# A change to a kernel

A Trainium2 kernel in raw Bass. Each change is traced through the code before it is run; then its result is given, and at the end why.

## The inputs

From the reference program:

~~~python
kernel_name = 'mk_gnn_resnorm_d4_gnn_r8_5fb842'
~~~

The reference program's inputs, by name, type and shape:

~~~text
x: float32 [12500, 64]
src: int32 [200000]
dst: int32 [200000]
edge_attr_16: float32 [200000, 16]
edge_attr_2: float32 [200000, 2]
L0_gnn_W_fc: float32 [64, 64]
L0_gnn_W_attn: float32 [1, 386]
L0_gnn_W_edge: float32 [2, 2]
L0_gnn_W_e2n: float32 [64, 2]
L0_gnn_W_m1: float32 [64, 64]
L0_gnn_W_m2: float32 [64, 64]
L2_gnn_W_att1: float32 [144, 144]
L2_gnn_b_att1: float32 [144]
L2_gnn_W_att2: float32 [1, 144]
L2_gnn_b_att2: float32 [1]
L2_gnn_W_lin: float32 [64, 64]
L2_gnn_b_lin: float32 [64]
L2_gnn_W_ih: float32 [192, 64]
L2_gnn_b_ih: float32 [192]
L2_gnn_W_hh: float32 [192, 64]
L2_gnn_b_hh: float32 [192]
L3_gnn_W: float32 [1, 128]
L3_gnn_b: float32 [1]
~~~

## The kernel

This version passes the check below. Parts that the changes do not touch are left out, as marked.

~~~python
from contextlib import ExitStack
import concourse.bass as bass
from concourse import mybir
F32 = mybir.dt.float32
BF16 = mybir.dt.bfloat16
I32 = mybir.dt.int32
ALU = mybir.AluOpType
ACT = mybir.ActivationFunctionType
AX = mybir.AxisListType.X
P = 128
NODES, D = 12500, 64
EDGES = 200000
NB = -(-NODES // P)
LASTN = NODES - (NB - 1) * P
EP, EK = 125, 1600
# ... lines 16 to 18 left out
W = 1568
NQ = P * W
# ... lines 21 to 24 left out
RING = 8
HC = 16
HSTEPS = EK // HC
# ... lines 28 to 31 left out
RE = E16 + 2
H1 = 2 * D + E16
K3 = 3
TW = D + 2
# ... lines 36 to 43 left out
class Stage:
    def __init__(self, sem, k, base=0):
        self.sem, self.k, self.base = sem, k, base
    def done(self, s):
        return self.sem, (s + 1) * self.k + self.base
    def part(self, s, j):
        return self.sem, s * self.k + j + self.base
class Chain:
    def __init__(self, sem):
        self.sem, self.n = sem, 0
# ... lines 54 to 82 left out
def build(nc, A, out):
    V, PE, AC, GP = nc.vector, nc.tensor, nc.scalar, nc.gpsimd
    with ExitStack() as top:
        def sbt(ctx, name, shape, dt=F32):
            return ctx.enter_context(nc.sbuf_tensor(name, shape, dt))
        def sem(name):
            return top.enter_context(nc.semaphore(name))
        shared = {}
        def again(name, k, n):
            if name not in shared:
                shared[name] = [sem(name), 0]
            st = Stage(shared[name][0], k, shared[name][1])
            shared[name][1] += k * n
            return st
        def dram(name, shape, dt=F32):
            return nc.dram_tensor(name, shape, dt).ap()
        sid = dram("sid", (N2,), I32)
        dsrc = dram("dsrc", (N2,), I32)
        node = {k: dram(f"node_{k}", (1 + N2,)) for k in "ds"}
        e_sorted = [dram(f"e_sorted{i}", (N2,)) for i in range(E2)]
        rec_s = dram("rec_s", (NQ, RE))
# ... lines 104 to 106 left out
        TWL = [TW, D, D, TW]
        table = [dram(f"table{l}", (NB * P, w)) for l, w in enumerate(TWL)]
# ... lines 109 to 114 left out
        marks = sbt(top, "marks", [P, 4, W])
        same = {k: marks[:, i, :] for i, k in enumerate("ds")}
        carry = {k: marks[:, 2 + i, :] for i, k in enumerate("ds")}
        base = sbt(top, "base", [P, W])
        node0 = {k: sbt(top, f"node0_{k}", [P, 1], I32) for k in "ds"}
        first_end = {k: sbt(top, f"first_end_{k}", [P, 1], I32) for k in "ds"}
        through = {k: sbt(top, f"through_{k}", [P, 1]) for k in "ds"}
        seed_at = {k: sbt(top, f"seed_at_{k}", [P, NB], I32) for k in "ds"}
        end_at = {k: sbt(top, f"end_at_{k}", [P, NB], I32) for k in "ds"}
# ... lines 124 to 128 left out
        e2_d = e2_raw[:, 0:E2 * W].rearrange("p (e k) -> p e k", e=E2)
# ... lines 130 to 136 left out
        padded = sem("padded")
        late_ids = sbt(top, "late_ids", [P, 64], I32)
        ALONE_EACH = 32
        alone_ids = sbt(top, "alone_ids", [P, ALONE_EACH], I32)
        late_rows = sbt(top, "late_rows", [P, 64, RE])
        zeros = late_rows[:].rearrange("p c w -> p (c w)")[:, 0:W // 2]
# ... lines 143 to 145 left out
        CHUNK = 14
        work = sbt(layer0, "work", [P, 2 * CHUNK * 2 * D])
        now, prior = work[:, 0:W], work[:, W:2 * W]
        powers = work[:].rearrange("p (v b t f) -> p v b t f", v=2, b=CHUNK, t=2)
        before = sbt(layer0, "before", [P, P])
# ... lines 151 to 154 left out
        spot_i = sbt(layer0, "spot_i", [P, 2, NB], I32)
# ... lines 156 to 165 left out
        keys = {k: sbt(setup, f"key_{k}", [EP, EK], I32) for k in "ds"}
        eid = sbt(setup, "eid", [EP, EK], I32)
        sign_i = sbt(setup, "sign_i", [P, 8], I32)
        sign = sbt(setup, "sign", [P, 8])
        area = sbt(setup, "area", [P, 2 * NB * D])
        part_of = lambda at, n: area[:, at:at + n]
        key = [part_of(i * TC, TC) for i in range(2)]
        load_e = [part_of((2 + E2 * i) * TC, E2 * TC).rearrange("p (e c) -> p e c", e=E2) for i in range(2)]
        swap = banks[:, 2 * 512:4 * 512].bitcast(I32)
        sorting = {}
        for k in "sd":
            sorting[k] = dict(stage=sem(f"stage_{k}"), flipped=sem(f"flipped_{k}"), kept=sem(f"kept_{k}"))
        def in_rows(j):
            return j >= FREE
        def moves():
            at, out_ = "rows", []
            for n, (k, j) in enumerate(merge_stages()):
                want = "columns" if in_rows(j) else "rows"
                if want != at:
                    out_.append((n, want, k))
                at = want
            return out_
        MOVES = {n: (i, want, k) for i, (n, want, k) in enumerate(moves())}
        def sort_layout():
            side, plan = 0, []
            n_ops = 0
            for n, (k, j) in enumerate(merge_stages()):
                entry = dict(n=n, k=k, j=j, signs=None, move=None)
# ... lines 194 to 250 left out
        IN_MOVE = dict(s=2, d=4)
        BARE_MOVES = 2
        LAST_MOVE = max(MOVES)
        def steps_between():
            table, i = {}, 0
            for n in sorted(MOVES):
                if MOVES[n][0] >= BARE_MOVES:
                    table["s", n - 1] = range(i, i + IN_MOVE["s"])
# ... lines 259 to 261 left out
            rest, past = 2 * HSTEPS - i - IN_MOVE["d"] * len(MOVES), 0
            for n in range(LAST_MOVE):
                if n + 1 in MOVES:
                    table["d", n] = range(i, i + IN_MOVE["d"])
                else:
                    past += 1
                    upto = rest * past // len(gaps)
                    table["d", n] = range(i, i + upto - rest * (past - 1) // len(gaps))
                i = table["d", n].stop
            return table, begun
        STEPS_AT, BEGUN = steps_between()
# ... lines 273 to 359 left out
        def sort_scalar(act, o, loads):
            s = sorting[o]
            used = 0
            for e in PLAN:
                n, k, j = e["n"], e["k"], e["j"]
                if e["move"] is not None:
                    i, want, side, ops = e["move"]
                    for w, to in enumerate([key[1 - side]] + ([loads[1 - e["load_from"]][:, w, :] for w in range(E2)]
                                                              if loads else [])):
                        for q in range(4):
# ... lines 370 to 375 left out
                            if w == 0 and want == "rows" and k < LEVELS:
# ... lines 377 to 395 left out
        ready = {k: sem(f"ready_{k}") for k in "ds"}
# ... lines 397 to 409 left out
        def setup_sync(sp):
            for k, a in (("s", "src"), ("d", "dst")):
                sp.dma_start(keys[k][:], A[a].rearrange("(p k) -> p k", p=EP)).then_inc(loaded, 16)
            weights_sync(sp)
            sp.dma_start(x_t, A["x_t"]).then_inc(w_loaded, 16)
            sp.dma_start(e2_all, A["e2"].rearrange("(p k) e -> p k e", p=EP)).then_inc(e2_in, 16)
            sp.dma_start(X[:, 0:NB - 1, :],
                         A["x"][0:(NB - 1) * P, :].rearrange("(b p) f -> p b f", p=P)).then_inc(x_loaded, 16)
            sp.wait_ge(padded, 1)
            sp.dma_start(X[0:LASTN, NB - 1, :], A["x"][(NB - 1) * P:, :]).then_inc(x_loaded, 16)
            sp.wait_ge(consts.sem, 1)
            z64 = seeds64[0:NQ, :].rearrange("(p c) f -> p (c f)", p=P)
            for i in range(2 * D):
                sp.dma_start(z64[:, i * (W // 2):(i + 1) * (W // 2)], zeros).then_inc(zeroed, 16)
            z1 = seeds1[0:NQ, :].rearrange("(p c) f -> p (c f)", p=P)
            for i in range(2):
                sp.dma_start(z1[:, i * (W // 2):(i + 1) * (W // 2)], zeros[:, 0:W // 2]).then_inc(zeroed, 16)
# ... lines 427 to 430 left out
            for k in "ds":
                sp.dma_start(node[k][None, 0:1], sign[0:1, 7:8]).then_inc(zeroed, 16)
            sp.wait_ge(zs["kept"].sem, Z_GROUPS)
            sp.dma_start(table[0].rearrange("(b p) w -> p b w", p=P), Z).then_inc(stored, 16)
# ... lines 435 to 437 left out
        def signs_vector(dve):
            link = lambda ins: make.link(dve, ins)
            V.memset(X[:, NB - 1, :], 0.0).then_inc(padded, 1)
# ... lines 441 to 447 left out
        def keys_s_vector(dve):
            link = lambda ins: make.link(dve, ins)
            a, b = key[0][0:EP, 0:EK].bitcast(I32), key[1][0:EP, 0:EK].bitcast(I32)
            link(V.memset(key[0][:].bitcast(I32), PAD_S))
# ... lines 452 to 457 left out
        def decode_s_vector(dve):
            link = lambda ins: make.link(dve, ins)
            a, b = key[SORTED][:].bitcast(I32), key[1 - SORTED][:].bitcast(I32)
            link(V.tensor_scalar(b, a, 31, -2147483648, ALU.arith_shift_right, ALU.bitwise_or))
            link(V.tensor_tensor(a, a, b, ALU.bitwise_xor))
            V.tensor_scalar(to_order(load_e[0][:, 0, :].bitcast(I32)), in_order(a), (1 << EID_BITS) - 1, None,
# ... lines 464 to 468 left out
        def store_s_scalar(act):
            act.wait_ge(ready["s"], 1)
            act.dma_start(sid.rearrange("(p c) -> p c", p=P),
                          load_e[0][:, 0, :].bitcast(I32)).then_inc(sorted_out["s"], 16)
            act.wait_ge(ready["s"], 2)
            act.dma_start(node["s"][1:].rearrange("(p c) -> p c", p=P), load_e[0][:, 1, :]).then_inc(sorted_out["s"], 16)
            act.wait_ge(sorted_out["s"], 32)
        sorted_out = {k: sem(f"sorted_out_{k}") for k in "ds"}
        flags_in = {k: sem(f"flags_in_{k}") for k in "ds"}
        cleared = make
        seeded = {}
        def seeds_of(l):
            if l not in seeded:
                seeded[l] = again("seeded", 16, NB + 1)
            return seeded[l]
        def scatter_seeds(l, k, blocks):
            to, val = (seeds64, lambda b: X[:, b, :]) if l == 2 else (seeds1, lambda b: near_seed[:, b:b + 1])
            for b in blocks:
                GP.indirect_dma_start(to, bass.IndirectOffsetOnAxis(seed_at[k][:, b:b + 1], 0), val(b),
                                      None).then_inc(seeds_of(l).sem, 16)
        G16 = 8
        LATE_AT = ((0, 22), (22, 14), (36, 16), (52, 12))
        LATE = sum(n for _, n in LATE_AT)
        ESTEPS = (W - LATE) // G16
        late_ids_in, late_in, late_saved = sem("late_ids_in"), sem("late_in"), sem("late_saved")
        def take_late(pool, part):
            a, n = LATE_AT[part]
            pool.wait_ge(late_ids_in, 16)
            for c in range(a, a + n):
                GP.indirect_dma_start(late_rows[:, c, :], None, A["rec16"],
                                      bass.IndirectOffsetOnAxis(late_ids[:, c:c + 1], 0)).then_inc(late_in, 16)
        def save_late(sp):
            sp.wait_ge(late_in, 16 * LATE)
            sp.dma_start(rec_s.rearrange("(p c) w -> p c w", p=P)[:, W - LATE:, :], late_rows[:]).then_inc(late_saved, 16)
            sp.wait_ge(late_saved, 16)
        taking = ExitStack()
        e_ids = base[:].bitcast(I32)
        e_rows = sbt(taking, "e_rows", [P, RING, G16, RE])
        E_SAVE = 4
        ESAVES = ESTEPS // E_SAVE
        per_half = lambda name, k: [again(f"{name}{h}", k, (ESAVES + 1 - h) // 2) for h in range(2)]
        e_ids_in = sem("e_ids_in")
        e_rows_in, e_saved = per_half("rows_in", 16 * G16 * E_SAVE), per_half("saved", 16)
        SEEDS_AT = 3 * ESTEPS // 4
        seated = sem("seated")
        def take_gpsimd(pool):
            pool.wait_ge(e_ids_in, 16)
            def one(s, r, u):
                if u % E_SAVE == 0 and later(s, RING):
                    pool.wait_ge(*e_saved[u // E_SAVE].done(r - 1))
                paced = BEGUN + s * (2 * HSTEPS - BEGUN) // ESTEPS
                pool.wait_ge(*hist["ds"[paced // HSTEPS]]["hot"].done(paced % HSTEPS))
                if s == SEEDS_AT:
                    pool.wait_ge(seated, 1)
                    scatter_seeds(0, "d", range(NB))
                for g in range(G16):
                    GP.indirect_dma_start(e_rows[:, u, g, :], None, A["rec16"],
                                          bass.IndirectOffsetOnAxis(e_ids[:, s * G16 + g:s * G16 + g + 1], 0)
                                          ).then_inc(e_rows_in[u // E_SAVE].sem, 16)
            in_turn(ESTEPS, RING, [(0, one)])
        def take_sync(sp):
            ids = sid[0:NQ].rearrange("(p c) -> p c", p=P)
            sp.dma_start(e_ids, ids).then_inc(e_ids_in, 16)
            sp.dma_start(late_ids[:], ids[:, W - LATE:]).then_inc(late_ids_in, 16)
            to = rec_s.rearrange("(p c) w -> p c w", p=P)
            def save(i, r, h):
                sp.wait_ge(*e_rows_in[h].done(r))
                n = E_SAVE * G16
                sp.dma_start(to[:, i * n:(i + 1) * n, :], e_rows[:, E_SAVE * h:E_SAVE * (h + 1), :, :]
                             ).then_inc(e_saved[h].sem, 16)
            in_turn(ESAVES, 2, [(0, save)])
            for h in range(2):
                sp.wait_ge(*e_saved[h].done((ESAVES + 1 - h) // 2 - 1))
        nodes0 = ExitStack()
        digit = {k: work[0:EP, i * EK:(i + 1) * EK].bitcast(BF16).rearrange("p (j c) -> p j c", j=2)
                 for i, k in enumerate("ds")}
        digit_i = eid
        count_j = sbt(nodes0, "count_j", [P, P, HC], BF16)
        chain = make
        link0 = lambda dve, ins: chain.link(dve, ins)
        iotas = sem("iotas")
        def iotas_gpsimd(pool):
            GP.iota(count_j[:], [[1, P], [0, HC]], base=0, channel_multiplier=0,
                    allow_small_or_imprecise_dtypes=True).then_inc(iotas, 1)
            GP.iota(node_no[:], [[P, NB]], base=0, channel_multiplier=1,
                    allow_small_or_imprecise_dtypes=True).then_inc(iotas, 1)
            GP.iota(p_no[:], [[0, 1]], base=0, channel_multiplier=W,
                    allow_small_or_imprecise_dtypes=True).then_inc(iotas, 1)
        def flags_sync(sp, k):
            if k == "s":
                sp.wait_ge(flags_free, 1)
            sp.dma_start(now, node[k][1:1 + NQ].rearrange("(p c) -> p c", p=P)).then_inc(flags_in[k], 16)
            sp.dma_start(prior, node[k][0:NQ].rearrange("(p c) -> p c", p=P)).then_inc(flags_in[k], 16)
        flags_free = sem("flags_free")
        def flags_vector(dve, k):
# ... lines 564 to 568 left out
            link(V.tensor_tensor_scan(now[:], same[k][:], ones[:, 0:1].to_broadcast([P, W]), 1.0, ALU.mult, ALU.mult))
            link(V.tensor_reduce(stat[:, 0:1], now[:], AX, ALU.add))
            link(V.tensor_scalar(through[k][:], stat[:, 0:1], float(W), None, ALU.is_equal))
# ... lines 572 to 575 left out
        def keys_d_vector(dve):
            link = lambda ins: make.link(dve, ins)
            a, b = key[0][0:EP, 0:EK].bitcast(I32), key[1][0:EP, 0:EK].bitcast(I32)
            link(V.memset(key[0][:].bitcast(I32), PAD_D))
# ... lines 580 to 588 left out
        def decode_d_vector(dve):
            link = lambda ins: make.link(dve, ins)
            a, b = key[SORTED][:].bitcast(I32), key[1 - SORTED][:].bitcast(I32)
# ... lines 592 to 597 left out
        def store_d_scalar(act):
            act.wait_ge(ready["d"], 1)
            act.dma_start(dsrc.rearrange("(p c) -> p c", p=P),
                          key[1 - SORTED][:].bitcast(I32)).then_inc(sorted_out["d"], 16)
# ... lines 602 to 615 left out
        hist = {k: dict(hot=again("hist_hot", 2, HSTEPS), summed=again("hist_sum", 1, HSTEPS)) for k in "ds"}
# ... lines 617 to 622 left out
        def hist_vector(dve):
            def one(i):
                k, s = "ds"[i // HSTEPS], i % HSTEPS
                h, summed = hist[k]["hot"], hist[k]["summed"]
                if i >= HOTS:
                    dve.wait_ge(*(summed.done(s - HOTS) if s >= HOTS else hist["d"]["summed"].done(i - HOTS)))
                for j, n in ((0, P), (1, NB)):
                    V.tensor_tensor(hot[j][0:EP, i % HOTS, 0:n, :], count_j[0:EP, 0:n, :],
# ... lines 631 to 633 left out
        def degree_vector(dve, k):
            i = "ds".index(k)
            dve.wait_ge(*hist[k]["summed"].done(HSTEPS - 1))
            V.tensor_copy(degree[k], ps[i][:, 0:NB]).then_inc(degree_in, 1)
        def hist_tensor(pe):
            def one(i):
                k, s = "ds"[i // HSTEPS], i % HSTEPS
                pe.wait_ge(*hist[k]["hot"].done(s))
                for c in range(HC):
                    mm = PE.matmul(ps["ds".index(k)][:, 0:NB], hot[0][0:EP, i % HOTS, :, c], hot[1][0:EP, i % HOTS, 0:NB, c],
                                   start=s == 0 and c == 0, stop=True, skip_group_check=True)
                mm.then_inc(hist[k]["summed"].sem, 1)
            return one
        placed = {k: sem(f"placed_{k}") for k in "ds"}
# ... lines 648 to 650 left out
        def places_tensor(pe, k):
            counts = place_bank(k)
            pe.wait_ge(degree_in, 1 + "ds".index(k))
            PE.matmul(counts[:, 0:NB], before[:], degree[k], start=True, stop=True)
            PE.matmul(counts[:, P:P + NB], ones[:], degree[k], start=True, stop=True).then_inc(placed[k], 1)
        def places_vector(dve, k):
            link = lambda ins: link0(dve, ins)
            dve.wait_ge(degree_in, 1 + "ds".index(k))
# ... lines 659 to 670 left out
            link(V.tensor_scalar(f, both, 1.0 / W, None, ALU.mult))
            link(V.tensor_copy(spot_i[:], f))
            link(V.tensor_copy(f, spot_i[:]))
            link(V.scalar_tensor_tensor(r, f, -float(W), both, ALU.mult, ALU.add))
            link(V.tensor_scalar(g, r, 0.0, None, ALU.is_lt))
            link(V.tensor_tensor(f, f, g, ALU.subtract))
            link(V.tensor_scalar(g, r, float(W), None, ALU.is_ge))
# ... lines 678 to 687 left out
            link(V.tensor_tensor(tmp, tmp, none, ALU.mult))
            link(V.tensor_tensor(s, s, tmp, ALU.add))
            link(V.tensor_copy(seed_at[k][:], s))
        HOTS, HOT = 3, P * HC // 2
        hot = [marks[:].rearrange("p i w -> p (i w)")[:, i * HOTS * HOT:(i + 1) * HOTS * HOT].bitcast(BF16)
               .rearrange("p (u n j) -> p u n j", u=HOTS, j=HC) for i in range(2)]
        z0 = ExitStack()
        x_t = part_of(2 * TC, NB // 2 * P)
        w_fc = sbt(z0, "w_fc", [D, 2, D])
        w_z = sbt(z0, "w_z", [P, TW])
        attn_cols = sbt(z0, "attn_cols", [D, 2 * K3])
        attn_edge = sbt(z0, "attn_edge", [E2, 1])
        w_edge = sbt(z0, "w_edge", [E2, E2])
        w_e2n_t = sbt(z0, "w_e2n_t", [E2, D])
        w_m = sbt(z0, "w_m", [D, 2, D])
        w_loaded = sem("w_loaded")
        weights = dict(made=sem("weights_made"), read=sem("weights_read"))
        zs = dict(made=Stage(sem("z_made"), 1), kept=Stage(sem("z_kept"), 1))
        near_made = sem("near_made")
        mean_summed, moment_summed, mean_spread, moment_spread = (
            sem(n) for n in ("mean_summed", "moment_summed", "mean_spread", "moment_spread"))
        mean_cut, moment_cut = sem("mean_cut"), sem("moment_cut")
        powers_of = {n: Stage(sem(f"powers_{n}"), 1) for n in ("dev", "square", "cube", "summed")}
        moments_in, roots_out = sem("moments_in"), sem("roots_out")
        stored = sem("stored")
        def weights_sync(sp):
            for to, a in ((w_fc[:, 0, :], "w_fc"), (w_fc[:, 1, :], "w_fc"), (w_z[0:D, 0:D], "w_fc_t"),
                          (w_z[D:, 0:D], "w_fc_t"), (attn_cols[:], "attn_cols"),
                          (attn_edge[:], "attn_edge"), (w_edge[:], "w_edge"), (w_e2n_t[:], "w_e2n_t"),
                          (w_m[:, 0, :], "w_m1"), (w_m[:, 1, :], "w_m2")):
                sp.dma_start(to, A[a]).then_inc(w_loaded, 16)
        N_WEIGHTS = 11
        MOMENT_OF = ((0, 1), (0, 4), (1, 2), (1, 5))
        def weights_tensor(pe):
            pe.wait_ge(w_loaded, 16 * N_WEIGHTS)
            w = ps[7]
            PE.matmul(w[:, 0:2], w_fc[:].rearrange("p i f -> p (i f)"), attn_cols[:, 0:K3 + 1:K3], start=True, stop=True)
            PE.matmul(w[:, 2:4], attn_edge[:].to_broadcast([E2, P]), w_edge[:], start=True, stop=True)
            for j in range(E2):
                PE.matmul(w[:, 4 + j * D:4 + (j + 1) * D], w_edge[:, j:j + 1].to_broadcast([E2, P]), w_e2n_t[:],
                          start=True, stop=True)
            for i, (m, v) in enumerate(MOMENT_OF):
                o = 4 + (E2 + i) * D
                mm = PE.matmul(w[:, o:o + D], attn_cols[:, v:v + 1].to_broadcast([D, P]), w_m[:, m, :], start=True,
                               stop=True)
# ... lines 733 to 743 left out
        def z_tensor(pe):
            pe.wait_ge(weights["read"], 4)
            for g in range(Z_GROUPS):
                if g >= 2:
                    pe.wait_ge(*zs["kept"].done(g - 2))
                for j in range(Z_EACH):
                    h, b = divmod(g * Z_EACH + j, NB // 2)
                    rows = slice(h * D, (h + 1) * D)
                    mm = PE.matmul(ps[2 + g % 2][:, j * TW:(j + 1) * TW], x_t[rows, b * P:(b + 1) * P], w_z[rows, :],
# ... lines 753 to 769 left out
        PARTS = [(i, g) for i in range(2) for g in range(NB // CHUNK)]
        def moments_vector(dve):
            link = lambda ins: link0(dve, ins)
            dve.wait_ge(mean_summed, 1)
            link(V.tensor_scalar(column[0:D, :], ps[0][0:D, 3 * P:3 * P + 2], 1.0 / EDGES, None, ALU.mult))
# ... lines 775 to 779 left out
            def deviate(c):
                i, g = PARTS[c]
                if c >= 2:
                    dve.wait_ge(*powers_of["summed"].done(c - 2))
                V.tensor_tensor(powers[:, c % 2, :, 1, :], Z[:, g * CHUNK:(g + 1) * CHUNK, 0:D],
                                mean[:, i, None, :].to_broadcast([P, CHUNK, D]),
                                ALU.subtract).then_inc(powers_of["dev"].sem, 1)
            def cube(c):
                dve.wait_ge(*powers_of["square"].done(c))
                V.tensor_tensor(powers[:, c % 2, :, 1, :], powers[:, c % 2, :, 0, :], powers[:, c % 2, :, 1, :],
                                ALU.mult).then_inc(powers_of["cube"].sem, 1)
            for c in range(len(PARTS) + 1):
                if c < len(PARTS):
                    deviate(c)
                if c:
                    cube(c - 1)
            dve.wait_ge(*powers_of["summed"].done(len(PARTS) - 1))
            V.memset(stat[:, 6:7], 0.0).then_inc(flags_free, 1)
            link(V.tensor_scalar(column[:], ps[5][:, 0:4:3], 1.0 / EDGES, None, ALU.mult))
# ... lines 799 to 811 left out
        def moments_tensor(pe):
# ... lines 813 to 815 left out
            for c, (i, g) in enumerate(PARTS):
                pe.wait_ge(*powers_of["cube"].done(c))
                for b in range(CHUNK):
                    mm = PE.matmul(ps[5][:, 2 * i:2 * i + 2], powers[:, c % 2, b, :, :].rearrange("p t f -> p (t f)"),
                                   degrees[:, :, g * CHUNK + b], start=g == 0 and b == 0,
                                   stop=g == NB // CHUNK - 1 and b == CHUNK - 1, skip_group_check=True)
                mm.then_inc(powers_of["summed"].sem, 1)
# ... lines 823 to 825 left out
        def moments_scalar(act):
            for c in range(len(PARTS)):
                act.wait_ge(*powers_of["dev"].done(c))
                AC.activation(powers[:, c % 2, :, 0, :], powers[:, c % 2, :, 1, :],
                              ACT.Square).then_inc(powers_of["square"].sem, 1)
# ... lines 831 to 835 left out
        DEGREE_AT, PLACE_AT, SEAT_AT = HSTEPS + 6, HSTEPS + 8, HSTEPS + 14
        def first_hist_vector(dve):
            one = hist_vector(dve)
            def after(n):
                if n + 1 in MOVES and MOVES[n + 1][0] < BARE_MOVES:
                    digits_vector(dve, "ds"[MOVES[n + 1][0]])
# ... lines 842 to 886 left out
                sort_tensor(pe, "s", [], hist_tensor(pe))
            @block.scalar
            def _(act):
                weights_scalar(act)
                z_scalar(act)
                sort_scalar(act, "s", [])
                store_s_scalar(act)
        with nc.Block() as block:
            @block.gpsimd
            def _(pool):
                take_gpsimd(pool)
            @block.sync
            def _(sp):
                take_sync(sp)
            @block.scalar
            def _(act):
                act.wait_ge(paired, 1)
                sort_scalar(act, "d", load_e)
                store_d_scalar(act)
            @block.vector
            def _(dve):
                keys_d_vector(dve)
                sort_vector(dve, "d", load_e, last_hist_vector(dve))
                decode_d_vector(dve)
            @block.tensor
            def _(pe):
                sort_tensor(pe, "d", load_e, last_hist_tensor(pe))
                means_tensor(pe)
        z0.close()
        nodes0.close()
        taking.close()
        setup.close()
        SEVENTHS = [(14 * g, 14) for g in range(7)]
        FIRST_AT = 2
        node0_made = sem("node0_made")
        near_in = sem("near_in")
        near_count = [0]
        tail = dict(turned=sem("tail_turned"), gaps=sem("tail_gaps"), factors=sem("tail_factors"),
                    first=sem("tail_first"), mixed=sem("tail_mixed"), back=sem("tail_back"), kept=sem("tail_kept"),
                    stored=sem("tail_stored"), free=sem("tail_free"))
        tail_chain = make
        node_chain = make
        LAYERS = [0]
# ... lines 930 to 935 left out
        def edge_layer(l, k, kind, got, extra=None, first_do={}, node_stage=None):
            soft, gated = kind != "sum", kind == "gated"
            G = 7 if gated else 14
            STEPS = W // G
# ... lines 940 to 942 left out
            LATE = 3 if gated else 2
            NEAR = soft and not gated
            LAYERS[0] += 0 if gated else 1
            with ExitStack() as ctx:
# ... lines 947 to 957 left out
                else:
                    sources = buf("sources", [P, W], I32)
                    rows = buf("rows", [P, RING, G, TWL[l]])
                    rows_of = lambda u: rows[:, u, :, 0:D]
# ... lines 962 to 967 left out
                if soft:
                    first = buf("first", [P, TWL[l]])
# ... lines 970 to 984 left out
                st = lambda n, c: again(n, c, STEPS)
                ring = lambda n, c: [again(f"{n}{u}", c, STEPS // RING + (u < STEPS % RING)) for u in range(RING)]
# ... lines 987 to 990 left out
                rows_in = [again(f"rows_in{u}", 16, sum(cols_by_pool(s) for s in steps_in(u))) for u in range(RING)]
# ... lines 992 to 994 left out
                saved = [again(f"saved{u}", 16, STEPS // KR + (u < STEPS % KR)) for u in range(KR)]
                saves = lambda u: STEPS // KR - 1 + (u < STEPS % KR)
                S = dict(kept=st("kept", G + 1 if gated else 3 if soft else 2), factor=st("factor", 1))
                if soft:
                    wrapped = again("wrapped", 1, STEPS // RING)
# ... lines 1000 to 1015 left out
                groups, then_do = node_stage(buf, idle)
                ended = [again(f"ended{i}", 16 * n, 1) for i, (_, n) in enumerate(groups)]
                nothing = lambda eng: None
                def edge_gpsimd(pool):
                    def one(s, r, u):
                        if soft and s == (FIRST_AT if l == 0 else 0):
                            if l == 0:
                                pool.wait_ge(node0_made, 1)
                            GP.indirect_dma_start(first[:], None, table[l],
                                                  bass.IndirectOffsetOnAxis(node0[k][:, 0:1], 0)
# ... lines 1026 to 1032 left out
                        for g in range(cols_by_pool(s)):
                            at = slab[:, u, g * RE + E16 + 1:g * RE + RE].bitcast(I32) if gated else \
                                sources[:, s * G + g:s * G + g + 1]
                            GP.indirect_dma_start(pair[:, u, g, 0:D] if gated else rows[:, u, g, :], None, table[l],
                                                  bass.IndirectOffsetOnAxis(at, 0)).then_inc(rows_in[u].sem, 16)
# ... lines 1038 to 1043 left out
                    GP.indirect_dma_start(ends[:], None, sums[l],
                                          bass.IndirectOffsetOnAxis(first_end[k][:, 0:1], 0)
                                          ).then_inc(tail["first"], 16)
                    pool.wait_ge(tail["stored"], 16 * layer)
                    for i, (a, n) in enumerate(groups):
                        for b in range(a, a + n):
                            GP.indirect_dma_start(got[:, b, :], None, sums[l],
                                                  bass.IndirectOffsetOnAxis(end_at[k][:, b:b + 1], 0)
# ... lines 1052 to 1054 left out
                def edge_sync(sp):
                    if not gated:
                        sp.dma_start(sources[:], dsrc[0:NQ].rearrange("(p c) -> p c", p=P)).then_inc(sources_in, 16)
                    if not gated and l == 0:
                        for_alone = dsrc[0:NQ].rearrange("(h i t j) -> t h i j", h=P // ALONE_EACH, t=STEPS // 4, j=4 * G)
                        with nc.allow_non_contiguous_dma(reason="single words of one column in 56, once"):
# ... lines 1061 to 1070 left out
                    if gated:
                        recs = rec_s.rearrange("(p c) w -> p (c w)", p=P)
                        seeds = seeds64[0:NQ, :].rearrange("(p c) w -> p c w", p=P)
                    def load(s, r, u):
                        if later(s, RING):
                            sp.wait_ge(*done("message", s - RING))
                        sp.dma_start(slab[:, u, 0:G * RE], recs[:, bass.ds(s * (G * RE), G * RE)]
                                     ).then_inc(slab_in[u].sem, 16)
                        sp.dma_start(pair[:, u, :, D:2 * D], seeds[:, bass.ds(s * G, G), :]
                                     ).then_inc(slab_in[u].sem, 16)
                    def save(s, r, u):
                        sp.wait_ge(*done("kept", s))
                        sp.dma_start(to[:, bass.ds(s * G, G), :],
                                     kept[:, s % KR, :, :]).then_inc(saved[s % KR].sem, 16)
                    def fetch_alone(s, r, u):
                        if not alone_at(l, s):
                            return
                        if s >= RING:
                            sp.wait_ge(*done(read_last, s - RING))
                        for h in range(P // ALONE_EACH):
                            q = s // 4 * (P // ALONE_EACH) + h
                            _, at = nc.values_load_multi_w_load_instructions(
                                alone_ids[q:q + 1, :], [mybir.EngineType.SP], min_val=0, max_val=NODES - 1,
                                skip_runtime_bounds_check_because="source nodes of real and padded places are under NODES")
                            for i in range(ALONE_EACH):
                                p = h * ALONE_EACH + i
                                sp.dma_start(rows[p:p + 1, u, G - 1, :], table[l][bass.ds(at[i], 1), :]
                                             ).then_inc(alone_in[s // 4 % 2], 16)
                    if not gated and l == 0:
                        sp.wait_ge(alone_ids_in, 16)
                    in_turn(STEPS, RING, [(0, load), (12, save)] if gated else [(0, fetch_alone)])
                    sp.wait_ge(tail["kept"], layer)
                    sp.dma_start(sums[l][SPECIAL:SPECIAL + P, :], special[:]).then_inc(tail["stored"], 16)
                    sp.wait_ge(tail["stored"], 16 * layer)
                    then_do.get("sync", nothing)(sp)
                    first_do.get("sync_end", nothing)(sp)
                def edge_vector(dve):
                    first_do.get("vector", nothing)(dve)
                    tl = lambda ins: tail_chain.link(dve, ins)
                    if gated:
                        cleared.link(dve, V.memset(kept[:, RING - 1, :, :], 0.0))
                    else:
                        cleared.link(dve, V.memset(factor[:], 0.0))
                        for h in range(2):
                            cleared.link(dve, V.memset(fresh[0][h][:, :, 0], 0.0))
                        V.memset(junk2[:, 0:1], 0.0).then_inc(factor_clear, 1)
                    cleared.link(dve, V.memset(special[:], 0.0))
                    cleared.link(dve, V.memset(sums_t[:, 0:1], 0.0))
                    if soft:
# ... lines 1120 to 1135 left out
                    cols = lambda s: bass.ds(s * G, G)
# ... lines 1137 to 1145 left out
                    def fill(g):
                        def one(s, r, u):
# ... lines 1148 to 1153 left out
                            go_on = runs_on[:, u, g:g + 1].bitcast(I32).to_broadcast([P, D])
# ... lines 1155 to 1170 left out
                    def far_score(s, r, u):
# ... lines 1172 to 1174 left out
                        V.tensor_tensor(score[:, u, 0, :, None], rows[:, u, :, D:D + 1], base[:, cols(s), None],
# ... lines 1176 to 1207 left out
                    def weigh(h):
                        a, n = ((0, FH), (FH, D - FH))[h]
                        def one(s, r, u):
                            dve.wait_ge(*done("weight", s))
                            w = fresh[s % 2][1][:, M - 1 - FH:M - FH, 1:G + 1]
                            V.tensor_tensor(fresh[s % 2][h][:, 0:n, 1:G + 1],
                                            rows[:, u, :, a:a + n].rearrange("p g f -> p f g"),
# ... lines 1215 to 1259 left out
                    add = [(LATE, add_sums(g)) for g in range(G)]
                    if gated:
# ... lines 1262 to 1264 left out
                        order += [(LATE, keep_best), (1, dot(0)), (1, dot(1)), (2, make_message)]
# ... lines 1266 to 1355 left out
                def edge_scalar(act):
# ... lines 1357 to 1366 left out
                    def take_rows(s, r, u):
                        if later(s, 2):
                            act.wait_ge(*done("totals", s - 2))
                        AC.copy(factor[:, s % 2, :, 1:G + 1],
                                same[k][:, None, bass.ds(s * G, G)].to_broadcast([P, FH, G])
# ... lines 1372 to 1377 left out
                        for h, (a, n) in enumerate(half):
                            AC.copy(fresh[s % 2][h][:, 0:n, 1:G + 1],
                                    rows[:, u, :, a:a + n].rearrange("p g f -> p f g")).then_inc(S["message"].sem, 1)
# ... lines 1381 to 1390 left out
                    def save(s, r, u):
                        act.wait_ge(*done("kept", s))
                        act.dma_start(to[:, bass.ds(s * G, G), :],
# ... lines 1394 to 1401 left out
                    def carry_runs(s, r, u):
                        if later(s, RING):
                            act.wait_ge(*done("filled", s - RING))
                        AC.copy(runs_on[:, u, :], same[k][:, bass.ds(s * G, G)]).then_inc(S["runs"].sem, 1)
# ... lines 1406 to 1444 left out
        def normed_nodes(l, groups, combine, store, seeds=None):
            size = max(n for _, n in groups)
            def stage(buf, idle):
# ... lines 1448 to 1450 left out
                centered, squared, spread, rooted, x_done = (
                    again(f"nodes_{n}", 1, len(groups)) for n in ("centered", "squared", "spread", "rooted", "x_done"))
# ... lines 1453 to 1455 left out
                def vector(dve, got, ended):
# ... lines 1457 to 1460 left out
                    for g, (a, n) in enumerate(groups):
# ... lines 1462 to 1473 left out
                def scalar(act):
                    for g, (a, n) in enumerate(groups):
# ... lines 1476 to 1481 left out
                def sync(sp):
                    for g, (a, n) in enumerate(groups):
# ... lines 1484 to 1486 left out
                def gpsimd(pool):
                    for g, (a, n) in enumerate(groups):
                        pool.wait_ge(*x_done.done(g))
                        scatter_seeds(seeds, "s", range(a, a + n))
                then = dict(vector=vector, scalar=scalar, sync=sync)
                if seeds is not None:
                    then["gpsimd"] = gpsimd
                return groups, then
# ... lines 1495 to 1514 left out
        def store_table(l):
            def store(sp, a, n):
                sp.dma_start(table[l].rearrange("(b p) w -> p b w", p=P)[:, a:a + n, :],
# ... lines 1518 to 1541 left out
        edge_layer(0, "d", "moments", got0, None,
                   dict(sync=nodes_sync, sync_late=lambda sp: flags_sync(sp, "s"), vector=nodes_vector,
# ... lines 1544 to 1565 left out
        def gated_weights_sync(sp):
            for to, a in ((w_in[0:D, :], A["w_att1_t"][D + E16:, :]), (w_in[D:, :], A["w_att1_t"][0:D, :]),
                          (w_out[:], A["w_att2"].to_broadcast([P, H1])),
                          (b_out[:], A["b_att2"][None, :].to_broadcast([P, 1])),
                          (w_hh_t[:], A["w_hh_t"]), (b_col[:], A["b_lin"][:, None]),
                          (b_row[:, 0:3 * D], A["b_ih"][None, :]), (b_row[:, 3 * D:6 * D], A["b_hh"][None, :]),
                          (b_row[:, 6 * D:], A["b_lin"][None, :]),
                          (w3[:].rearrange("p e f -> p (e f)"), A["w3"].to_broadcast([P, 2 * D])),
                          (b3[:], A["b3"][None, :].to_broadcast([P, 1]))):
                sp.dma_start(to, a).then_inc(w2_loaded, 16)
            sp.wait_ge(w2_clear, 1)
            for to, a in ((w_all[0:D, 0:2 * D], A["w_ih_t"][:, 0:2 * D]), (w_all[0:D, 3 * D:4 * D], A["w_ih_t"][:, 2 * D:]),
                          (w_all[D:, 4 * D:], A["w_lin_t"]), (w_lin[:, D:], A["w_lin"])):
                sp.dma_start(to, a).then_inc(w2_loaded, 16)
            for g in range(7):
                sp.dma_start(w_each[g * RE:g * RE + E16, g, :], A["w_att1_t"][D:D + E16, :]).then_inc(w2_loaded, 16)
                sp.dma_start(w_each[g * RE + E16:g * RE + E16 + 1, g, :],
                             A["b_att1"][None, :]).then_inc(w2_loaded, 16)
# ... lines 1584 to 1607 left out
        edge_layer(1, "d", "sum", got, None,
                   dict(sync=gated_weights_sync, vector=gated_weights_vector, tensor=gated_weights_tensor,
                        gpsimd_tail=lambda pool: take_late(pool, 2), gpsimd_end=lambda pool: take_late(pool, 3),
                        sync_end=save_late),
                   normed_nodes(1, SEVENTHS, combine1, store_table(2), 2))
        layer_ctx.close()
        def gated_nodes(groups):
            size, J = max(n for _, n in groups), 4
            parts = [(g, a + o, min(J, n - o), o) for g, (a, n) in enumerate(groups) for o in range(0, n, J)]
            closes = {b: p[0] for b, p in enumerate(parts) if b + 1 == len(parts) or parts[b + 1][0] != p[0]}
            N = len(parts)
            def stage(buf, idle):
                used = [0, 0]
                def within(i, n, w):
                    at = used[i]
                    used[i] += 2 * n * w
                    return idle[i][:, at:used[i]].rearrange("p (u n w) -> p u n w", u=2, w=w)
                two, gates = within(0, J, 2 * D), within(0, J, 2 * D)
                two_t = within(0, 1, J * P)[:, :, 0, :]
                cand, diff = within(0, J, D), within(0, J, D)
                Y, sq, Z3 = within(0, size, D), within(1, size, D), within(1, size, TW)
                none, over, mean_n, var_n = (buf(f"{n}_n", [P, 2, size]) for n in ("none", "over", "mean", "var"))
                chain = node_chain
                of_part = lambda n: again(f"gru_{n}", 1, N)
                of_group = lambda n: again(f"gru_{n}", 1, len(groups))
                mixed, owned, turned, kept, made, gated, reset, tanh, new, biased = (
                    of_part(n) for n in ("mixed", "owned", "turned", "kept", "made", "gated", "reset", "tanh", "new",
                                         "biased"))
                sums_of = lambda u: ((both[u], 0, 2 * D), (hidden_in[u], 2 * D, 2 * D), (message_in[u], 4 * D, D))
                centered, squared, spread, rooted, x_done, near_done, copied = (
                    of_group(n) for n in ("centered", "squared", "spread", "rooted", "x_done", "near", "copied"))
                z_stored = [sem(f"z_stored{i}") for i in range(2)]
                ways = lambda bank, w: [ps[bank + v][:, 0:J * w].rearrange("p (j f) -> p j f", f=w) for v in range(2)]
                both, hidden_in, message_in = ways(0, 2 * D), ways(2, 2 * D), ways(4, D)
                each = lambda a, n: a[:, :, None].to_broadcast([P, n, D])
                def of(b):
                    g, a, n, o = parts[b]
                    return g, g % 2, a, n, o, b % 2
                def whole(b):
                    g = closes[b]
                    a, n = groups[g]
                    return g, g % 2, a, n
                def vector(dve, got, ended):
                    link = lambda ins: chain.link(dve, ins)
                    link(V.memset(eps[:], EPS))
                    def mix(b, *_):
                        g, v, a, n, o, u = of(b)
                        if o == 0:
                            dve.wait_ge(*ended[g].done(0))
                            a0, all_ = groups[g]
# ... lines 1658 to 1665 left out
                    def candidate(b, *_):
                        g, v, a, n, o, u = of(b)
# ... lines 1668 to 1672 left out
                    def update(b, *_):
                        g, v, a, n, o, u = of(b)
# ... lines 1675 to 1681 left out
                    def center(b, *_):
# ... lines 1683 to 1687 left out
                        link(V.copy_predicated(y, each(none[:, v, 0:n].bitcast(I32), n), x))
# ... lines 1689 to 1715 left out
                def scalar(act):
                    def own(b, *_):
                        g, v, a, n, o, u = of(b)
# ... lines 1719 to 1721 left out
                    def keep(b, *_):
                        g, v, a, n, o, u = of(b)
# ... lines 1724 to 1727 left out
                    def set_bias(b, *_):
                        g, v, a, n, o, u = of(b)
# ... lines 1730 to 1733 left out
                        for to, at, w in sums_of(u):
                            ins = AC.copy(to[:, 0:n, :], bias_all[:, None, at:at + w].to_broadcast([P, n, w]))
                        ins.then_inc(biased.sem, 1)
                    def sigmoid_half(b, *_):
                        g, v, a, n, o, u = of(b)
# ... lines 1739 to 1742 left out
                    def bend(b, *_):
                        g, v, a, n, o, u = of(b)
                        act.wait_ge(*reset.done(b))
                        AC.activation(cand[:, u, 0:n, :], cand[:, u, 0:n, :], ACT.Tanh).then_inc(tanh.sem, 1)
                    def square(b, *_):
# ... lines 1748 to 1767 left out
                    in_turn(N, 2, [(0, own), (3, bend), (2, sigmoid_half), (1, set_bias), (1, keep), (4, square), (5, root),
                                   (6, copy_rows)])
                def tensor(pe):
                    def turn(b, *_):
                        g, v, a, n, o, u = of(b)
# ... lines 1773 to 1779 left out
                    def project(b, *_):
                        g, v, a, n, o, u = of(b)
                        pe.wait_ge(*kept.done(b))
                        pe.wait_ge(*biased.done(b))
                        for j in range(n):
                            for to, at, w in sums_of(u):
                                mm = PE.matmul(to[:, j, :], two_t[:, u, j * P:(j + 1) * P], w_all[:, at:at + w],
# ... lines 1787 to 1789 left out
                def sync(sp):
                    for g, (a, n) in enumerate(groups):
                        sp.wait_ge(*near_done.done(g))
                        sp.wait_ge(*copied.done(g))
                        sp.dma_start(table[3].rearrange("(b p) w -> p b w", p=P)[:, a:a + n, :],
                                     Z3[:, g % 2, 0:n, :]).then_inc(z_stored[g % 2], 16)
                    for i in range(2):
                        sp.wait_ge(z_stored[i], 16 * ((len(groups) + 1 - i) // 2))
                def gpsimd(pool):
                    for g, (a, n) in enumerate(groups):
                        pool.wait_ge(*near_done.done(g))
                        scatter_seeds(3, "d", range(a, a + n))
                return groups, dict(vector=vector, scalar=scalar, tensor=tensor, sync=sync, gpsimd=gpsimd)
# ... lines 1803 to 1805 left out
        edge_layer(2, "s", "gated", got, dict(w_in=w_in, w_out=w_out, b_out=b_out, w_edge=w_each), {},
# ... lines 1807 to 1813 left out
_SHAPES = dict(x="x", src="src", dst="dst", edge_attr_16="e16", edge_attr_2="e2", L0_gnn_W_fc="w_fc",
# ... lines 1815 to 1819 left out
def kernel(**inputs):
# ... lines 1821 to 1824 left out
    arrays, A = {}, {}
    def give(name, a):
        a = np.ascontiguousarray(a)
        arrays["in_" + name] = a
        A[name] = nc.dram_tensor("in_" + name, a.shape, mybir.dt.from_np(a.dtype), kind="ExternalInput").ap()
# ... lines 1830 to 1835 left out
    give("rec16", np.concatenate([e16, np.ones((EDGES, 1), np.float32), dst[:, None].view(np.float32)], axis=1))
# ... lines 1837 to 1843 left out
    build(nc, A, out)
    r = run_bass_kernel_spmd(nc, [arrays], core_ids=[0])
    return r.results[0]["out"]
~~~

## The check

Each version is built for the chip and then run in the instruction-level simulator with its race detector on. The run must end, and the outputs must be finite and agree with the reference within bounds. A version can fail by a data race, a semaphore race, a deadlock, NaN or inf, wrong values, a read of memory that it has not written, or a refusal by the build. The simulator fills memory that was never written with NaN and refuses most reads of bytes that still belong to an earlier tile. The race detector takes semaphore waits and drains, with what follows from them, as order. Queue order serves between TensorE's matmuls and transposes, except in the row-tile case below; on another engine it does not order a compute instruction's write after an earlier compute instruction's read, whatever the distance. It also counts as data races, when nothing orders them, two engines on one PSUM bank and 32-partition quadrant, reads included; two matmuls from different row tiles of one tiling mode into one bank and quadrant; and two Pool instructions in which different Q7 cores both read or both write the same 16 partitions, the cores being counted from each operand's start partition. A wait on an engine's compute instruction covers its earlier compute instructions. Most reads of SBUF or PSUM bytes last written under another tensor's name are refused, padding included.

## Change 1, to the kernel above

~~~diff
--- before.py
+++ after.py
@@ -1094,7 +1094,7 @@
                                 skip_runtime_bounds_check_because="source nodes of real and padded places are under NODES")
                             for i in range(ALONE_EACH):
                                 p = h * ALONE_EACH + i
-                                sp.dma_start(rows[p:p + 1, u, G - 1, :], table[l][bass.ds(at[i], 1), :]
+                                sp.dma_start(rows[p:p + 1, u, G - 1, :].bitcast(mybir.dt.uint8), table[l].rearrange('n w -> (n w)').bitcast(mybir.dt.uint8)[bass.ds(at[i], 4 * TWL[l])].rearrange('(o w) -> o w', o=1)
                                              ).then_inc(alone_in[s // 4 % 2], 16)
                     if not gated and l == 0:
                         sp.wait_ge(alone_ids_in, 16)
~~~

### Trace

1. The diff has one hunk, in `fetch_alone` of `edge_layer`. The destination `rows[p:p + 1, u, G - 1, :]` becomes the same slice bitcast to uint8. The source `table[l][bass.ds(at[i], 1), :]` becomes `table[l]` flattened, bitcast to uint8, sliced by `bass.ds(at[i], 4 * TWL[l])`, and reshaped to one row. The increment on `alone_in[s // 4 % 2]` by 16 stays. No wait, slot or semaphore changes.

2. Shapes. `rows = buf("rows", [P, RING, G, TWL[l]])`. The guard `if not gated and l == 0: sp.wait_ge(alone_ids_in, 16)` and `alone_at(l, s)` indicate layer 0, where `TWL = [TW, D, D, TW]` gives TW = D + 2 = 66. The old destination is [1, 66] fp32, 264 bytes. The new destination is [1, 264] uint8, the same 264 bytes at the same address. The new source is `ds(at[i], 264)`, 264 uint8 elements, then "(o w) -> o w" with o=1 gives [1, 264]. The two sides agree in shape and dtype, so no cast is asked of a DMA issued from SP, which would need the GpSimd queue.

3. Offset units. In the old form, `bass.ds(at[i], 1)` indexes dim 0 of `table[l]` of shape (NB * P, 66), so the byte start is at[i] * 264. In the new form the sliced dim is the flat byte dim with step 1, so the byte start is at[i] * 1. Is `at[i]` perhaps already a byte offset? It comes from `values_load_multi_w_load_instructions(alone_ids[q:q + 1, :], ..., min_val=0, max_val=NODES - 1, ...)`, with the reason "source nodes of real and padded places are under NODES". It is a node number below 12500. Nothing multiplies it by 264.

4. Values by hand. For at[i] = 0 the bytes are 0..263, which is row 0 and right. For at[i] = 1 they are bytes 1..264, straddling fp32 words by one byte; row 1 should be 264..527. For at[i] = 6000 they are 6000..6263, starting inside row 22 (22 * 264 = 5808), 192 bytes in. For at[i] = 12499 they are 12499..12762, inside rows 47 and 48. Almost every alone row gets wrong bytes.

5. Could it be out of bounds? NB = ceil(12500/128) = 98, so the table has 98 * 128 * 264 = 3311616 bytes. The largest end is 12499 + 264 = 12763. It is inside, and the table's first rows were written by the store of `Z` into `table[0]`. The memory read is initialised, since Z covers all 98 blocks and X's last block is cleared by `V.memset(X[:, NB - 1, :], 0.0)`.

6. Legality. A byte dtype may start at any address, so the element-alignment rule in the Trainium skill's SBUF page does not refuse a start off 4 bytes. Destination partition comes from dim 0, one partition; the later dim is contiguous with step 1. The rearrange of a contiguous DRAM tensor to (n w) is a single step-1 dim of 12544 * 66 elements, and the bitcast widens it fourfold. Slicing it by a register value with static length 264 stays inside: max 12498 + 1 + 264 is below 3311616, so a bounds check of `ds` passes. Whether the split by o=1 of a dynamic AP is accepted is not shown to be a problem; it only adds a size-1 dim.

7. Order. The wait `sp.wait_ge(*done(read_last, s - RING))` before the refill is untouched, and the count is 128 DMAs of 16 per step, as before. DMA completion still posts 16 to the same semaphore. No new race arises; the DRAM bytes read are in the same table, after its store, and no writer touches it during the layer as printed.

8. Effect of the misread bytes. An unaligned start forms an fp32 from the top three bytes of one word (shifted low) and the low byte of the next as the sign and exponent byte. Mantissa low bytes are near random, so an exponent of 255 needs that byte to be 0x7F or 0xFF and the next bit set: about 1 in 256 per word for starts with at[i] mod 4 != 0. With at most STEPS/4 = 112/4 = 28 fetched steps of 128 rows of 66 words (W = 1568, G = 14), there are at most about 236000 words, three quarters misaligned, likely giving hundreds of NaN or inf, plus many huge finite values. These rows feed `far_score` from column D and the message multiply over columns 0 to D. NaN or inf therefore arises in the scores or messages before any output comparison.

9. Weighing: the row stride factor of 264 is lost, certain on every schedule. The values are wrong, and the misaligned words make NaN or inf all but sure, met ahead of a finite wrong result. Only if none of the odd words were NaN or inf would the finite mismatch be first. The forecast is NaN or inf, with wrong values second.

Verdict before the run: it produces NaN or inf (chance of passing: 3 in 100).

### Result

The version produced NaN or inf.

~~~text
NonfiniteError: l0_rows has 17 nan elements, 0.027901785714285712%
~~~

## Trying a fix

Step 3 of the trace found this: the node number `at[i]` serves as a byte offset. The 17 nan elements in `l0_rows` are words assembled at such starts, as step 8 describes. The repair must restore the stride of `4 * TWL[l]` bytes per node.

~~~diff
--- before.py
+++ after.py
@@ -1095,5 +1095,5 @@
                             for i in range(ALONE_EACH):
                                 p = h * ALONE_EACH + i
-                                sp.dma_start(rows[p:p + 1, u, G - 1, :].bitcast(mybir.dt.uint8), table[l].rearrange('n w -> (n w)').bitcast(mybir.dt.uint8)[bass.ds(at[i], 4 * TWL[l])].rearrange('(o w) -> o w', o=1)
+                                sp.dma_start(rows[p:p + 1, u, G - 1, :].bitcast(mybir.dt.uint8), table[l].rearrange('n w -> (n w)').bitcast(mybir.dt.uint8).rearrange('(n w) -> n w', w=4 * TWL[l])[bass.ds(at[i], 1), :]
                                              ).then_inc(alone_in[s // 4 % 2], 16)
                     if not gated and l == 0:
~~~

The flat byte view is split into rows of `4 * TWL[l]` bytes before the dynamic slice, so `at[i]` picks byte row `at[i]`, starting at 264 times the node number. Both sides are [1, 264] uint8, and the copy stays a byte copy. Waits, the 16 per transfer and the slots are unchanged, so no race or count is at stake. The remaining risk is the build refusing the split view with a register index, which is small. Chance of passing: 93 in 100.

The patched version passed the check.

The run confirms that splitting the byte view into rows of `4 * TWL[l]` before the slice cures the fault; the patched version was not run on a chip. The copy stays a uint8 copy. Given up is the change's slice of the flat view by a byte offset: the index counts rows again. The other place is the slice start, `at[i]` scaled by `4 * TWL[l]`, which no run tested.

## Why change 1 failed

A slice start counts units of the sliced dim. The rule comes from the code: before the change, `table[l][bass.ds(at[i], 1), :]` sliced dim 0, whose step is a whole row, and that step turned a node number into the right address. A chip would probably read the same wrong bytes: the SBUF page of the Trainium skill lets a 1-byte dtype start anywhere, though it states this for SBUF and PSUM operands and this source is in DRAM.

The trace in hindsight. Steps 3 and 4 decided it. Step 8 foresaw the NaN and how it forms.

Slips. Step 8: NaN "arises in the scores or messages"; it is already in the fetched words of `l0_rows`. Step 8 also takes "the low byte of the next as the sign and exponent byte"; that holds for at[i] mod 4 = 1, while 2 and 3 put the second and third byte there. Step 5 supports Z by X's memset; the printed matmul forms it from `x_t` and `w_z`.

That layer 0 is fetched so rested on the unseen `alone_at`; the name `l0_rows` bears it out, but does not settle that no other layer is. The build accepted the reshaped byte slice, closing step 6's doubt.

To carry over. When an access pattern with a register offset is recast to another view, ask what one step of the sliced dim is now. Either keep a dim whose step is the old unit, as the patch does with its byte rows, or scale the register's value to the new unit; rescaling the slice length alone is not enough.
